# Macaron block: half-step routed FFN, linear attention, half-step routed FFN

A Trainium2 kernel in raw Bass, and a series of changes to it. Each change is traced through the code, then its result is given.

The kernel runs a top-1 routed feed-forward twice (`n` = 0 and 1), with chunked linear attention between. For each `n`, DVE normalises the tiles of `x` into `f`, PE turns `f` and forms affinities, and a chain of DVE instructions, with PE matmuls for the counts and the inverse, turns these into expert counts, slots and row indices. A loop over expert tiles then passes rows through `turn_rows`, `scaled`, `up`, the two `relu` halves on ACT and DVE, `down` and `result`, with two PSUM parities and rings of four row buffers. DVE adds half of `f` and `half_alpha` times the gathered expert rows to `x`. Each engine has its own instruction stream, and counting semaphores, one set per `n` in `FfnSignals`, order them.

## The inputs

The reference program's inputs, by name, type and shape:

~~~text
L0_attn_x: float32 [2, 1024, 128]
L0_attn_qkv_w: float32 [128, 384]
L0_attn_qkv_b: float32 [384]
L0_attn_out_w: float32 [128, 128]
L0_attn_out_b: float32 [128]
L0_attn_proj: float32 [16, 8, 64]
L0_ffn_centroids: float32 [8, 128]
L0_ffn_ln_g: float32 [8, 128]
L0_ffn_ln_b: float32 [8, 128]
L0_ffn_w1: float32 [8, 128, 512]
L0_ffn_b1: float32 [8, 512]
L0_ffn_w2: float32 [8, 512, 128]
L0_ffn_b2: float32 [8, 128]
~~~

## The kernel

This version passes the check below. Parts that the changes do not touch are left out, as marked.

~~~python
from contextlib import ExitStack
import concourse.bass as bass
from concourse import mybir
P = 128
F32 = mybir.dt.float32
I32 = mybir.dt.int32
F32R = mybir.dt.float32r
BF16 = mybir.dt.bfloat16
ALU = mybir.AluOpType
ACT = mybir.ActivationFunctionType
AX_X = mybir.AxisListType.X
LN_EPS = 1e-5
DEN_EPS = 1e-6
class FfnSignals:
    def __init__(self, sem, n):
        self.stats1 = sem(f"stats1_{n}")
        self.aggr1 = sem(f"aggr1_{n}")
        self.dev1 = sem(f"dev1_{n}")
        self.rstd1 = sem(f"rstd1_{n}")
        self.norm1 = sem(f"norm1_{n}")
        self.var2 = sem(f"var2_{n}")
        self.dev2 = sem(f"dev2_{n}")
# ... lines 23 to 29 left out
        self.route = sem(f"route_{n}")
        self.onehot = sem(f"onehot_{n}")
        self.counts = sem(f"counts_{n}")
        self.table = sem(f"table_{n}")
        self.place_hot = sem(f"place_hot_{n}")
        self.inverse = sem(f"inverse_{n}")
        self.sources = sem(f"sources_{n}")
        self.targets = sem(f"targets_{n}")
        self.weights = sem(f"weights_{n}")
        self.rows_turned = sem(f"rows_turned_{n}")
        self.inputs = sem(f"inputs_{n}")
        self.up = sem(f"up_{n}")
        self.relu_act = sem(f"relu_act_{n}")
        self.relu_dve = sem(f"relu_dve_{n}")
        self.down = sem(f"down_{n}")
        self.rows_out = sem(f"rows_out_{n}")
        self.halved = sem(f"halved_{n}")
        self.result = sem(f"result_{n}")
        self.rows_loaded = [sem(f"rows_loaded{r}_{n}") for r in range(4)]
        self.rows_stored = [sem(f"rows_stored{r}_{n}") for r in range(4)]
        self.mix_loaded = [sem(f"mix_loaded{q}_{n}") for q in range(4)]
def macaron_block(nc, x_in, qkv_w, qkv_b, out_w, out_b, proj, centroids, ln_g, ln_b, w1, b1, w2, b2, out):
    B, L, D = x_in.shape
    H, HD, M = proj.shape
    E, _, F = w1.shape
    NT = B * L // P
    FC = F // P
    NS = (B * L + E * (P - 1)) // P
    NB = 4
    PAIRS = H // 2
    CHUNKS = L // P
    GROUPS = CHUNKS // NB
# ... lines 62 to 64 left out
    AGGR = 6
    W1, W2, B2, B1, GG, BB = 0, F, F + FC * P, F + FC * P + D, F + FC * P + D + FC, F + FC * P + D + FC + 1
    REC = BB + 1
    R_B1, R_G, R_B, R_C, R_QB, NR = 0, E * FC, E * FC + E, E * FC + 2 * E, E * FC + 3 * E, E * FC + 3 * E + 2
    xn_rows = nc.dram_tensor("xn_rows", [NT * P, D], F32, kind="Internal").ap()
    ffn_rows = nc.dram_tensor("ffn_rows", [(NT + NS) * P, D], F32, kind="Internal").ap()
    ctx = ExitStack()
    with ctx:
        def sb(name, shape, dt=F32):
            return ctx.enter_context(nc.sbuf_tensor(name, shape, dt))
        def sem(name):
            return ctx.enter_context(nc.semaphore(name))
        psum = ctx.enter_context(nc.psum_tensor("psum", [P, 8, 512], F32))
# ... lines 78 to 222 left out
        block = ctx.enter_context(nc.Block())
        def ring(o):
            return (1 + o) % 4
        def ring_value(i, o):
            return i * 4 + (12 + 16 * ((o + 1) // 4))
        def early(i, o, n):
            return isinstance(i, int) and i + o < n
        LOOP_FROM, LOOP_TO = 5, NS - 2
        WIDE_G = 2 + 2 * PAIRS + 2 * NB
        WIDE_B = GROUPS * WIDE_G - 2
        KEY_ROWS = 1 + 2 * PAIRS
        def wide(b, g, idx):
            return b * WIDE_B + (1 + WIDE_G * g + idx)
        FEATURE_BANKS = 6
        def wide_bank(idx):
            if 1 <= idx <= 2 * PAIRS:
                return (idx + 3) % FEATURE_BANKS
            return (1 + idx) % 2
        def turn_idx(g):
            return WIDE_G - 1 if g < GROUPS - 1 else WIDE_G - 3
        @block.sync
        def _(sp):
            for q in range(NT // NB):
                sp.dma_start(x[:, q * NB:(q + 1) * NB, :],
                             x_in.rearrange("b (t p) d -> p (b t) d", p=P)[:, q * NB:(q + 1) * NB, :]
                             ).then_inc(x_loaded[q], 16)
            sp.wait_ge(small_loaded, 80)
            sp.dma_start(records[:, :, W1:W1 + F], w1.rearrange("e d f -> d e f")).then_inc(experts_loaded, 16)
            sp.dma_start(qkv_sb[:, :], qkv_w).then_inc(attn_loaded, 16)
            sp.dma_start(proj_sb[:, :], proj.rearrange("h d m -> (h d) m")).then_inc(attn_loaded, 16)
            for c in range(FC):
                sp.dma_start(records[:, :, W2 + c * D:W2 + (c + 1) * D],
                              w2[:, c * P:(c + 1) * P, :].rearrange("e p d -> p e d")).then_inc(experts_loaded, 16)
            sp.dma_start(records[:, :, B2:B2 + D],
                          b2.rearrange("(o e) d -> o e d", o=1).broadcast_to([P, E, D])).then_inc(experts_loaded, 16)
            sp.dma_start(v_bias[:, :], qkv_b.rearrange("(a d) -> a d", d=D)[2:3, :].broadcast_to([P, D])
                          ).then_inc(attn_loaded, 16)
            sp.dma_start(outw_sb[:, :], out_w).then_inc(attn_loaded, 16)
            sp.dma_start(out_bias[:, :], out_b.rearrange("(a d) -> a d", a=1).broadcast_to([P, D])
                          ).then_inc(attn_loaded, 16)
            for n in range(2):
                s = ffn[n]
                for q in range(NT // NB):
                    sp.wait_ge(s.norm2, NB * (q + 1))
                    sp.dma_start(xn_rows.rearrange("(t p) d -> p t d", p=P)[:, q * NB:(q + 1) * NB, :],
                                 xn[:, q * NB:(q + 1) * NB, :]).then_inc(s.xn_stored, 16)
                for o in range(-2, 2):
                    sp.wait_ge(s.rows_stored[ring(o)], ring_value(LOOP_TO, o))
                for q in range(NT // NB):
                    sp.dma_start(mix[:, q * NB:(q + 1) * NB, :],
                                 ffn_rows.rearrange("(t p) d -> p t d", p=P)[:, q * NB:(q + 1) * NB, :]
                                 ).then_inc(s.mix_loaded[q], 16)
                if n == 1:
                    for q in range(NT // NB):
                        sp.wait_ge(s.result, NB * (q + 1))
                        sp.dma_start(out.rearrange("b (t p) d -> p (b t) d", p=P)[:, q * NB:(q + 1) * NB, :],
                                     x[:, q * NB:(q + 1) * NB, :]).then_inc(out_stored, 16)
                    sp.wait_ge(out_stored, 16 * (NT // NB))
        @block.gpsimd
        def _(pool):
# ... lines 283 to 296 left out
            nc.gpsimd.iota(first_rank[:, :], pattern=[[-1, E]], base=E, channel_multiplier=0,
                           allow_small_or_imprecise_dtypes=True).then_inc(consts, 1)
            nc.gpsimd.iota(tile_edges[:, :], pattern=[[P, NT]], base=0, channel_multiplier=0,
                           allow_small_or_imprecise_dtypes=True).then_inc(consts, 1)
            nc.gpsimd.iota(slots[:, :], pattern=[[1, NS + 1]], base=0, channel_multiplier=0,
                           allow_small_or_imprecise_dtypes=True).then_inc(consts, 1)
            nc.gpsimd.iota(places[:, :], pattern=[[1, P]], base=0, channel_multiplier=0,
                           allow_small_or_imprecise_dtypes=True).then_inc(consts, 1)
            nc.gpsimd.iota(partition[:, :], pattern=[[0, 1]], base=0, channel_multiplier=1,
                           allow_small_or_imprecise_dtypes=True).then_inc(consts, 1)
            nc.gpsimd.iota(spare_row[:, :], pattern=[[P, NS + 1]], base=NT * P, channel_multiplier=1,
                           allow_small_or_imprecise_dtypes=True).then_inc(consts, 1)
            nc.gpsimd.affine_select(out=head_block[:, :], in_=head_block[:, :], compare_op=ALU.is_ge, fill=0.0,
                                    base=0, pattern=[[-HD, H]], channel_multiplier=1).then_inc(consts, 1)
# ... lines 311 to 330 left out
            for n in range(2):
                s = ffn[n]
                if n == 1:
                    with pool.Fori(0, B) as b:
                        for g in range(GROUPS):
# ... lines 336 to 338 left out
                            for k in range(NB):
                                nc.gpsimd.tensor_tensor(
                                    v_pair[:, g, k, :, 0:18].rearrange("p r (a d) -> p r a d", a=2)[:, :, :, 0:HD],
                                    src[:, k], bias, ALU.add).then_inc(v_ready, 1)
                                flat = v_head[:, g, k, :, :, :].rearrange("p r a w -> p r (a w)")
                                for a in range(2):
                                    nc.gpsimd.tensor_tensor(flat[:, :, 41 * a:41 * a + HD], src[:, k, :, a, :],
                                                            bias[:, :, a, :], ALU.add).then_inc(v_ready, 1)
                pool.wait_ge(s.xn_stored, 16 * (NT // NB))
                pool.wait_ge(s.sources, 1)
                AHEAD = 4
# ... lines 350 to 366 left out
        def _(act):
# ... lines 368 to 374 left out
            def deviation(out_ap, var_ap, signal):
                nc.scalar.activation(out_ap, var_ap, ACT.Sqrt, bias=eps_col[:, 0:1]).then_inc(signal, 1)
            def blocks(q):
                return slice(q * NB, (q + 1) * NB)
            act.wait_ge(filled, 6)
            nc.scalar.activation(warm[:, :], eps_col[:, :], ACT.Sqrt)
            for n in range(2):
                s = ffn[n]
                for step in range(NT // NB + 1):
# ... lines 384 to 391 left out
                    if n == 1 and step == NT // NB - 1:
                        act.wait_ge(s.aggr1, AGGR * (NT // NB + 1))
                        deviation(dev_f[:, :], mv_f[:, 1, :], s.dev1)
                act.wait_ge(s.var2, 2 if n == 0 else 2 * (NT // NB + 1))
                deviation(dev_b[:, :], var_b[:, NB:NB + NT], s.dev2)
                act.wait_ge(s.rstd2, 1)
                for t in range(NT):
                    nc.scalar.activation(xn[:, t, :], f[:, t, :], ACT.Copy, scale=rstd_b[:, t:t + 1]
                                         ).then_inc(s.norm2, 1)
                act.wait_ge(s.route, 1)
                nc.scalar.activation(alpha[:, :], best[:, :], ACT.Sigmoid).then_inc(s.gate, 1)
                def relu(i, o, par):
                    act.wait_ge(s.up, 2 * (i + o) + 1)
                    for c in range(FC // 2):
                        nc.scalar.activation(hid[:, par, c, :], psum[:, 4 + 2 * par, c * P:(c + 1) * P], ACT.Relu,
                                             bias=rec[:, ring(o), B1 + c:B1 + c + 1]).then_inc(s.relu_act, 1)
                def fetch(i, o):
                    at = act.value_load(owner[0:1, bass.ds(i + o, 1)], min_val=0, max_val=(E - 1) * REC)
                    if not early(i, o, 4):
                        act.wait_ge(s.rows_out, i + (o - 3))
                    flat = records[:, :, :].rearrange("p e r -> p (e r)")
                    nc.scalar.activation(rec[:, ring(o), :], flat[:, bass.ds(at, REC)], ACT.Copy
                                         ).then_inc(s.weights, 1)
                if n == 0:
                    act.wait_ge(experts_loaded, 16 * (2 + FC))
                    act.wait_ge(records_ready, 3)
                act.wait_ge(s.table, 1)
                for o in range(-1, 1):
# ... lines 420 to 445 left out
                def keys_rows(b, g, k):
                    if (g, k) != (0, 0):
                        act.wait_ge(stateT_done, b * (CHUNKS - 1) + (NB * g + k))
                    for h in range(2):
                        idx = KEY_ROWS + 2 * k + h
                        act.wait_ge(wide_done, wide(b, g, idx) + 1)
                        nc.scalar.activation(k_rows[:, 4 * h:4 * h + 4, :], psum[:, wide_bank(idx), :], ACT.Copy
                                             ).then_inc(wide_read, 1)
                def heads_turn(b, c):
                    act.wait_ge(heads_turned, b * CHUNKS + (c + 1))
                    nc.scalar.activation(heads_T[:, :], psum[:, 6, 0:P], ACT.Copy).then_inc(heads_T_ready, 1)
                act.wait_ge(b_feat_ready, 1)
                with act.Fori(0, B) as b:
                    for g in range(GROUPS):
                        act.wait_ge(wide_done, wide(b, g, 0) + 1)
                        nc.scalar.activation(v_raw[:, :, :], psum[:, 1, :], ACT.Copy).then_inc(wide_read, 1)
                        for r in range(PAIRS):
                            for a, dst in ((0, qT), (1, kT)):
                                idx = 1 + 2 * r + a
                                act.wait_ge(wide_done, wide(b, g, idx) + 1)
                                nc.scalar.activation(dst[:, r, :], psum[:, wide_bank(idx), :], ACT.Relu,
                                                     bias=b_feat[:, r, a:a + 1]).then_inc(wide_read, 1)
                                if g == 1 and idx == 6:
                                    heads_turn(b, NB * g - 1)
                        act.wait_ge(ffn[1].aggr1, b * (AGGR * GROUPS) + AGGR * (g + 1))
                        deviation(dev_f[:, :], mv_f[:, 1, :], ffn[1].dev1)
                        for k in range(NB):
# ... lines 473 to 481 left out
                                                     ).then_inc(x_high_ready, 1)
                            act.wait_ge(o_done, b * CHUNKS + (c + 1))
                            nc.scalar.activation(o_sb[:, :, :], psum[:, 6, 0:2 * P], ACT.Copy).then_inc(o_read, 1)
                            if k == 1:
                                act.wait_ge(a_aggr, b * (AGGR * GROUPS) + AGGR * (g + 2))
                                deviation(dev_a[:, :], mv_a[:, 1, :], a_dev)
                            if k < NB - 1 or g == GROUPS - 1:
                                heads_turn(b, c)
        @block.tensor
        def _(pe):
            def turn(bank, at, src):
                return nc.tensor.transpose(psum[:, bank, at:at + src.shape[0]], src, ident[0:src.shape[0], 0:src.shape[0]])
            def stay_warm(count):
                for _ in range(count):
                    nc.tensor.matmul(psum[:, 7, 0:P], ident[:, :], ident[:, :], start=True, stop=True)
            pe.wait_ge(consts, 1)
            stay_warm(12)
            pe.wait_ge(small_loaded, 80)
            nc.tensor.transpose(psum[:, 3, 0:NR], rows[:, :], ident[0:NR, 0:NR]).then_inc(cols_psum, 1)
            for n in range(2):
                s = ffn[n]
                def turn_f(q):
                    pe.wait_ge(s.norm1, NB * (q + 1 + n))
                    if q >= 2:
                        pe.wait_ge(s.f_turned_sb, q - 1)
                    for t in range(NB):
                        last = turn(q % 2, t * P, f[:, q * NB + t, :])
                    last.then_inc(s.f_turned, 1)
                def affinity(q):
                    pe.wait_ge(s.f_turned_sb, q + 1)
                    if n == 0 and q == 0:
                        pe.wait_ge(cols_ready, 1)
                    for t in range(q * NB, (q + 1) * NB):
                        last = nc.tensor.matmul(psum[:, 2, t * E:(t + 1) * E], f_turned[:, t, :],
                                                cols[:, R_C:R_C + E], start=True, stop=True)
                    return last
                turn_f(0)
                for q in range(1, NT // NB):
                    if n == 0 or q == 3:
                        affinity(q - 1)
                        stay_warm(0 if n == 0 else 4)
                        turn_f(q)
                    else:
                        turn_f(q)
                        affinity(q - 1)
                last = affinity(NT // NB - 1)
                last.then_inc(s.affinity, 1)
                stay_warm(3)
                if n == 0:
                    pe.wait_ge(consts, 11)
                pe.wait_ge(s.onehot, 1)
                hot = onehot[:, :, :].rearrange("p e t -> p (e t)")
                nc.tensor.matmul(psum[:, 3, 0:E * NT], later[:, :], hot, start=True, stop=True)
                nc.tensor.matmul(psum[:, 3, E * NT:2 * E * NT], ones[:, :], hot, start=True, stop=True
                                 ).then_inc(s.counts, 1)
                stay_warm(14)
                for q in range(NT // NB):
                    pe.wait_ge(s.place_hot, q + 1)
                    for t in range(q * NB, (q + 1) * NB):
                        last = nc.tensor.matmul(psum[:, 2, 0:3 * (NS + 1)], place_hot[:, t, :],
                                                tile_hot[:, t, :, :].rearrange("p a s -> p (a s)"),
                                                start=(t == 0), stop=(t == NT - 1))
                last.then_inc(s.inverse, 1)
                stay_warm(10)
                def turn_rows(i, o, par):
                    pe.wait_ge(s.rows_loaded[ring(o)], ring_value(i, o))
                    turn(par, 0, rows_in[:, ring(o), :]).then_inc(s.rows_turned, 1)
                def up(i, o, par):
                    pe.wait_ge(s.inputs, i + (o + 1))
                    for c in range(FC):
                        last = nc.tensor.matmul(psum[:, 4 + 2 * par + c // 2, (c % 2) * P:(c % 2 + 1) * P],
                                                rec[:, ring(o), W1 + c * P:W1 + (c + 1) * P], lnT[:, par, :],
                                                start=True, stop=True)
                        if c % 2:
                            last.then_inc(s.up, 1)
                def down(i, o, par):
                    pe.wait_ge(s.relu_act, 2 * (i + o) + 2)
                    pe.wait_ge(s.relu_dve, 2 * (i + o) + 2)
                    for c in range(FC):
                        last = nc.tensor.matmul(psum[:, 2 + par, 0:D], hid[:, par, c, :],
                                                rec[:, ring(o), W2 + c * D:W2 + (c + 1) * D],
                                                start=(c == 0), stop=(c == FC - 1))
                    last.then_inc(s.down, 1)
                def tile_step(i, o):
                    up(i, o, (1 + o) % 2)
                    if not (isinstance(i, int) and i + o == NS - 1):
                        turn_rows(i, o + 1, o % 2)
                    if not early(i, o, 1):
                        down(i, o - 1, o % 2)
                pe.wait_ge(s.targets, 1)
# ... lines 572 to 587 left out
                pe.wait_ge(wide_ready, 1)
                wide_flat = proj_wide[:, :, :].rearrange("p h m -> p (h m)")
                for j in range(4):
                    nc.tensor.matmul(psum[:, 4 + j, :], w_turned[:, j // 2, :],
                                     wide_flat[:, (j % 2) * 512:(j % 2 + 1) * 512], start=True, stop=True
                                     ).then_inc(w_feat_psum, 1)
                for r in range(PAIRS):
                    last = nc.tensor.matmul(psum[:, 1, 2 * r:2 * r + 2], wide_flat[:, r * P:(r + 1) * P],
                                            cols[:, R_QB:R_QB + 2], start=True, stop=True)
                last.then_inc(b_feat_psum, 1)
                pe.wait_ge(b_feat_ready, 1)
                pe.wait_ge(w_low_ready, 4)
                stay_warm(16)
                pe.wait_ge(a_norm, NB)
                for t in range(NB):
                    last = turn(0, t * P, xa[:, t, :])
                last.then_inc(wide_done, 1)
                def values(b, g):
                    pe.wait_ge(wide_read, wide(b, g, 0))
                    for k in range(NB):
                        last = nc.tensor.matmul(psum[:, 1, k * P:(k + 1) * P], xaT[:, k, :], qkv_sb[:, 2 * D:3 * D],
                                                start=True, stop=True)
                    last.then_inc(wide_done, 1)
                def features(b, g, r):
                    if r == 0:
                        pe.wait_ge(x_low_ready, b * GROUPS + (g + 1))
                    for a in range(2):
# ... lines 615 to 620 left out
                        for u, (w_part, x_part) in enumerate(parts):
                            last = nc.tensor.matmul(psum[:, wide_bank(idx), :], w_part[:, a, r * P:(r + 1) * P],
                                                    x_part[:, :, :].rearrange("p k t -> p (k t)"),
                                                    start=(u == 0), stop=(u == 2))
                        last.then_inc(wide_done, 1)
                def score(g, k, half):
                    at = slice(k * P, (k + 1) * P)
                    for r in range(4):
                        for a in range(2):
                            last = nc.tensor.matmul(psum[:, 2 + 2 * half + a, r * P:(r + 1) * P],
                                                    kT[64 * a:64 * a + 64, 4 * half + r, at],
                                                    qT[64 * a:64 * a + 64, 4 * half + r, at], start=True, stop=True)
                            if r == 3:
                                last.then_inc(scored, 1)
                def key_rows(b, g, k):
                    for h in range(2):
                        idx = KEY_ROWS + 2 * k + h
                        pe.wait_ge(wide_read, wide(b, g, idx) - 1)
                        for r in range(4):
                            last = turn(wide_bank(idx), r * P, kT[:, 4 * h + r, k * P:(k + 1) * P])
                        last.then_inc(wide_done, 1)
                def turn_next(b, g):
                    idx = turn_idx(g)
                    pe.wait_ge(wide_read, wide(b, g, idx) - 1)
                    pe.wait_ge(a_norm, b * (NB * GROUPS) + NB * (g + 2))
                    for t in range(NB):
                        last = turn(wide_bank(idx), t * P, xa[:, t, :])
                    last.then_inc(wide_done, 1)
# ... lines 649 to 670 left out
                def turn_context(b, c):
                    pe.wait_ge(o_read, b * CHUNKS + (c + 1))
                    for half in range(2):
                        last = turn(6, half * P, o_sb[:, half, :])
                    last.then_inc(o_turned, 1)
                def state_sums(b, g, k):
                    pe.wait_ge(wide_read, wide(b, g, KEY_ROWS + 2 * k + 1) + 1)
                    for half in range(2):
                        for r in range(4):
                            last = nc.tensor.matmul(psum[32 * r:32 * r + 32, 7, half * P:(half + 1) * P],
                                                    v_pair[:, g, k, 4 * half + r, :], k_rows[:, 4 * half + r, :],
                                                    start=True, stop=True)
                    last.then_inc(stateT_done, 1)
                def turn_state(b, c):
                    pe.wait_ge(stateT_added, b * (CHUNKS - 1) + (c + 1))
                    for half in range(2):
                        last = turn(7, half * P, stateT[:, half, :])
                    last.then_inc(state_turned, 1)
                def turn_heads(b, c):
                    pe.wait_ge(heads_ready, b * CHUNKS + (c + 1))
                    turn(6, 0, heads_out[:, :, :, :].rearrange("p r a d -> p (r a d)")).then_inc(heads_turned, 1)
                def project(b, c):
                    pe.wait_ge(heads_T_ready, b * CHUNKS + (c + 1))
                    nc.tensor.matmul(psum[:, 6, 0:D], heads_T[:, :], outw_sb[:, :], start=True, stop=True
                                     ).then_inc(projected, 1)
# ... lines 696 to 733 left out
        def _(dve):
            def norm_stats(source, stats_to, mv, stats_signal, aggr_signal, blocks_before):
# ... lines 736 to 746 left out
                nc.vector.scalar_tensor_tensor(out=halves[:, 3, :], in0=halves[:, 1, :], scalar=0.25,
                                               in1=halves[:, 1, :], op0=ALU.mult, op1=ALU.mult
                                               ).then_inc(aggr_signal, 1)
                nc.vector.tensor_scalar(mv[:, 0, :], halves[:, 0, :], 0.5, None, ALU.mult).then_inc(aggr_signal, 1)
                dve.wait_ge(aggr_signal, steps + 5)
                nc.vector.scalar_tensor_tensor(out=mv[:, 1, :], in0=halves[:, 2, :], scalar=1.0 / D,
                                               in1=halves[:, 3, :], op0=ALU.mult, op1=ALU.add
                                               ).then_inc(aggr_signal, 1)
            def norm_apply(source, dest, mv, dev_, rstd_, dev_signal, rstd_signal, norm_signal, blocks_before):
                dve.wait_ge(dev_signal, blocks_before + 1)
                nc.vector.reciprocal(rstd_, dev_).then_inc(rstd_signal, 1)
                dve.wait_ge(rstd_signal, blocks_before + 1)
                for k in range(NB):
                    nc.vector.tensor_scalar(dest(k), source(k), mv[:, 0, k:k + 1], rstd_[:, k:k + 1],
                                            ALU.subtract, ALU.mult).then_inc(norm_signal, 1)
            def tiles_of(data, first):
                return lambda k: data[:, bass.ds(first + k, 1), :].squeeze(1)
            def variance_of_normed(to, shrunk_, var, rstd_, signal, blocks_before):
                nc.vector.tensor_tensor(shrunk_, var, rstd_, ALU.mult).then_inc(signal, 1)
                dve.wait_ge(signal, blocks_before * 2 + 1)
                nc.vector.tensor_tensor(to, shrunk_, rstd_, ALU.mult).then_inc(signal, 1)
            def second_stats(blocks_before):
                norm_stats(tiles_of(x_all, blocks_before * NB), stats_f, mv_f, ffn[1].stats1, ffn[1].aggr1,
                           blocks_before)
            def second_apply(blocks_before):
                norm_apply(tiles_of(x_all, blocks_before * NB), tiles_of(f_all, blocks_before * NB), mv_f,
                           dev_f[:, :], rstd_f[:, :], ffn[1].dev1, ffn[1].rstd1, ffn[1].norm1, blocks_before)
                variance_of_normed(var_b[:, bass.ds(blocks_before * NB, NB)], shrunk_f[:, :], mv_f[:, 1, :],
                                   rstd_f[:, :], ffn[1].var2, blocks_before)
            for n in range(2):
                s = ffn[n]
                if n == 0:
                    for step in range(NT // NB + 1):
                        if step < NT // NB:
                            q = slice(step * NB, (step + 1) * NB)
                            dve.wait_ge(x_loaded[step], 16)
                            norm_stats(tiles_of(x, step * NB), stats[:, q, :], mv1[:, :, q], s.stats1, s.aggr1, step)
                        if step == 1:
                            dve.wait_ge(cols_psum, 1)
                            nc.vector.tensor_copy(cols[:, :], psum[:, 3, 0:NR]).then_inc(cols_ready, 1)
                        if step > 0:
                            q = slice((step - 1) * NB, step * NB)
                            norm_apply(tiles_of(x, (step - 1) * NB), tiles_of(f, (step - 1) * NB), mv1[:, :, q],
                                       dev[:, q], rstd[:, q], s.dev1, s.rstd1, s.norm1, step - 1)
                    variance_of_normed(var_b[:, NB:NB + NT], shrunk[:, :], mv1[:, 1, :], rstd[:, :], s.var2, 0)
                else:
                    second_stats(NT // NB)
                    second_apply(NT // NB)
                dve.wait_ge(s.norm1, NT if n == 0 else NT + NB)
                for q in range(NT // NB):
                    at = slice(q * NB, (q + 1) * NB)
                    nc.vector.scalar_tensor_tensor(out=x[:, at, :], in0=f[:, at, :], scalar=0.5, in1=x[:, at, :],
                                                   op0=ALU.mult, op1=ALU.add).then_inc(s.halved, 1)
                route = [0]
                def link(ins, count=1):
                    route[0] += count
                    ins.then_inc(s.route, 1)
                    dve.wait_ge(s.route, route[0])
                def over_t(ap, width):
                    return ap.unsqueeze(2).broadcast_to([P, ap.shape[1], width])
                def over_first(ap, count):
                    return ap.unsqueeze(1).broadcast_to([P, count, ap.shape[1]])
                dve.wait_ge(s.dev2, 1)
                nc.vector.reciprocal(rstd_b[:, :], dev_b[:, :]).then_inc(s.rstd2, 1)
                dve.wait_ge(s.affinity, 1)
# ... lines 812 to 815 left out
                link(nc.vector.tensor_tensor(is_best[:, :, :], aff, over_t(best[:, :], E), ALU.is_ge))
                link(nc.vector.tensor_tensor(ranked[:, :, :], is_best[:, :, :], over_first(first_rank[:, :], NT), ALU.mult))
                link(nc.vector.reduce_max(best_rank[:, :], ranked[:, :, :], AX_X))
                nc.vector.tensor_tensor(onehot[:, :, :].rearrange("p e t -> p t e"), ranked[:, :, :],
# ... lines 820 to 825 left out
                link(nc.vector.tensor_tensor_scan(flat(run[:, :, :]), flat(go_on[:, :, :]),
                                                  psum[:, 3, E * NT:2 * E * NT], 0.0, ALU.mult, ALU.add))
                link(nc.vector.tensor_tensor(over[:, :, :], over_t(run[:, :, NT - 1], NT),
                                             over_first(tile_edges[:, :], E), ALU.is_gt))
                nc.vector.reduce_sum(tiles_e[:, 1:1 + E], over[:, :, :], AX_X).then_inc(s.route, 1)
                link(nc.vector.tensor_tensor(flat(rank_at[:, :, :]), psum[:, 3, 0:E * NT], flat(run[:, :, :]),
                                             ALU.add), 2)
                link(nc.vector.tensor_tensor_scan(tiles_upto[:, :], ones[:, 0:1 + E], tiles_e[:, :], 0.0,
                                                  ALU.mult, ALU.add))
                link(nc.vector.scalar_tensor_tensor(out=placed_at[:, :, :], in0=over_t(tiles_upto[:, 0:E], NT),
                                                    scalar=float(P), in1=rank_at[:, :, :],
                                                    op0=ALU.mult, op1=ALU.add))
                link(nc.vector.tensor_tensor(chosen_at[:, :, :], placed_at[:, :, :], onehot[:, :, :], ALU.mult))
                with nc.allow_low_precision("whole numbers below 4096"):
                    link(nc.vector.reduce_sum(pos[:, :], chosen_at[:, :, :].rearrange("p e t -> p t e"), AX_X))
# ... lines 841 to 845 left out
                nc.vector.tensor_scalar(tile_hot[:, :, 1, :], tile_hot[:, :, 0, :], partition[:, 0:1], None,
                                        ALU.mult)
                nc.vector.tensor_tensor(tile_hot[:, :, 2, :], tile_hot[:, :, 0, :],
                                        over_t(tile_edges[:, :], NS + 1), ALU.mult)
                for q in range(NT // NB):
                    nc.vector.tensor_tensor(place_hot[:, q * NB:(q + 1) * NB, :], over_first(places[:, :], NB),
# ... lines 852 to 858 left out
                link(nc.vector.tensor_tensor(passed[:, :, :], over_t(slots[:, :], E), over_first(tiles_upto[:, 1:1 + E], NS + 1), ALU.is_ge))
                link(nc.vector.reduce_sum(owner_f[:, :], passed[:, :, :], AX_X))
                nc.vector.tensor_scalar(owner[:, :], owner_f[:, :], float(E - 1), float(REC), ALU.min, ALU.mult
                                        ).then_inc(s.table, 1)
                link(nc.vector.tensor_tensor(taken_row[:, :], inv[:, 0, :], spare_row[:, :], ALU.mult))
                link(nc.vector.tensor_tensor(empty_row[:, :], spare_row[:, :], taken_row[:, :], ALU.subtract))
                dve.wait_ge(s.sources, 1)
                nc.vector.tensor_tensor(target[:, :], source[:, :], empty_row[:, :], ALU.add).then_inc(s.targets, 1)
                if n == 0:
                    dve.wait_ge(attn_loaded, 80)
                    nc.vector.tensor_tensor(proj_wide[:, :, :], over_first(proj_sb[:, :], H),
                                            over_t(head_block[:, :], M), ALU.mult).then_inc(wide_ready, 1)
                dve.wait_ge(s.gate, 1)
                nc.vector.tensor_scalar(half_alpha[:, :], alpha[:, :], 0.5, None, ALU.mult).then_inc(s.halved, 1)
                def scaled(i, o, par):
                    dve.wait_ge(s.rows_turned, i + (o + 1))
                    dve.wait_ge(s.weights, i + (o + 1))
                    nc.vector.tensor_scalar(lnT[:, par, :], psum[:, par, 0:P], rec[:, ring(o), GG:GG + 1],
                                            rec[:, ring(o), BB:BB + 1], ALU.mult, ALU.add).then_inc(s.inputs, 1)
                def relu(i, o, par):
                    dve.wait_ge(s.up, 2 * (i + o) + 2)
                    for c in range(FC // 2, FC):
                        nc.vector.tensor_scalar(hid[:, par, c, :], psum[:, 5 + 2 * par, (c - 2) * P:(c - 1) * P],
                                                rec[:, ring(o), B1 + c:B1 + c + 1], 0.0, ALU.add, ALU.max
                                                ).then_inc(s.relu_dve, 1)
                def result(i, o, par):
                    dve.wait_ge(s.down, i + (o + 1))
                    if not early(i, o, 4):
                        dve.wait_ge(s.rows_stored[ring(o)], ring_value(i, o - 4))
                    nc.vector.tensor_tensor(rows_out[:, ring(o), :], psum[:, 2 + par, 0:D],
                                            rec[:, ring(o), B2:B2 + D], ALU.add).then_inc(s.rows_out, 1)
                def tile_step(i, o):
                    if not (isinstance(i, int) and i + o == NS - 1):
                        scaled(i, o + 1, o % 2)
                    relu(i, o, (1 + o) % 2)
                    if not early(i, o, 1):
                        result(i, o - 1, o % 2)
# ... lines 896 to 904 left out
                def split_x(fours_before):
                    dve.wait_ge(x_high_ready, fours_before + 1)
                    nc.vector.tensor_tensor(xaT_low[:, :, :].rearrange("p k t -> p (k t)"), psum[:, 0, :],
                                            xaT_high[:, :, :].rearrange("p k t -> p (k t)").bitcast(F32),
                                            ALU.subtract).then_inc(x_low_ready, 1)
                def add_ffn(q):
                    dve.wait_ge(s.mix_loaded[q], 16)
                    for t in range(q * NB, (q + 1) * NB):
                        nc.vector.scalar_tensor_tensor(out=x[:, t, :], in0=mix[:, t, :], scalar=half_alpha[:, t:t + 1],
                                                       in1=x[:, t, :], op0=ALU.mult, op1=ALU.add
                                                       ).then_inc(s.result, 1)
                if n == 0:
                    for j in range(4):
                        dve.wait_ge(w_high_ready, j + 1)
                        at = slice((j % 2) * 512, (j % 2 + 1) * 512)
                        nc.vector.tensor_tensor(w_low[:, j // 2, at], psum[:, 4 + j, :],
                                                w_high[:, j // 2, at].bitcast(F32), ALU.subtract
                                                ).then_inc(w_low_ready, 1)
                dve.wait_ge(s.halved, NT // NB + 1)
                add_ffn(0)
                if n == 0:
# ... lines 926 to 938 left out
                def mask(b, c, quad):
                    dve.wait_ge(scored, b * (4 * CHUNKS) + (4 * c + quad + 1))
                    nc.vector.tensor_tensor(scores[:, c % 2, quad, :, :],
                                            psum[:, 2 + quad, :].rearrange("p (r t) -> p r t", t=P),
                                            over_first(causal[:, :], NB), ALU.mult).then_inc(masked, 1)
                ctx4 = psum[:, 6, 0:2 * P].rearrange("p (r w) -> p r w", w=32)[:, :, 0:18].rearrange(
                    "p r (a w) -> p r a w", a=2)
                def divide(b, c):
                    dve.wait_ge(o_turned, b * CHUNKS + (c + 1))
                    nc.vector.tensor_scalar(den[:, :, :].unsqueeze(3), ctx4[:, :, :, HD:HD + 1], DEN_EPS, None,
                                            ALU.add).then_inc(den_ready, 1)
                    dve.wait_ge(den_ready, b * CHUNKS + (c + 1))
                    nc.vector.reciprocal(inv_den[:, :, :], den[:, :, :]).then_inc(inv_ready, 1)
                    dve.wait_ge(inv_ready, b * CHUNKS + (c + 1))
                    nc.vector.tensor_tensor(heads_out[:, :, :, :], ctx4[:, :, :, 0:HD],
                                            inv_den[:, :, :].unsqueeze(3).broadcast_to([P, PAIRS, 2, HD]),
                                            ALU.mult).then_inc(heads_ready, 1)
                def add_state(b, c):
                    dve.wait_ge(stateT_done, b * (CHUNKS - 1) + (c + 1))
                    sums = psum[:, 7, 0:2 * P].rearrange("p (h m) -> p h m", m=P)
                    if c == 0:
                        nc.vector.tensor_copy(stateT[:, :, :], sums).then_inc(stateT_added, 1)
                    else:
                        dve.wait_ge(stateT_added, b * (CHUNKS - 1) + c)
                        nc.vector.tensor_tensor(stateT[:, :, :], sums, stateT[:, :, :], ALU.add
                                                ).then_inc(stateT_added, 1)
                def split_state(b, c):
                    dve.wait_ge(state_turned, b * (CHUNKS - 1) + (c + 1))
                    dve.wait_ge(state_ready, b * CHUNKS + (c + 1))
                    turned = psum[:, 7, 0:2 * P].rearrange("p (r w) -> p r w", w=32)
                    nc.vector.tensor_copy(state[0:64, :, 0:9], turned[0:64, :, 0:9])
                    nc.vector.tensor_copy(state[64:P, :, 9:18], turned[64:P, :, 9:18]).then_inc(state_ready, 1)
                def add_out(b, c):
                    dve.wait_ge(projected, b * CHUNKS + (c + 1))
                    if c > 0:
                        dve.wait_ge(residual, b * CHUNKS + c)
                    nc.vector.tensor_tensor(proj_out[:, :], psum[:, 6, 0:D], out_bias[:, :], ALU.add
                                            ).then_inc(projected_sb, 1)
                    dve.wait_ge(projected_sb, b * CHUNKS + (c + 1))
                    at = bass.ds(b * CHUNKS + c, 1)
                    nc.vector.tensor_tensor(x[:, at, :], x[:, at, :], proj_out[:, :].unsqueeze(1), ALU.add
                                            ).then_inc(residual, 1)
# ... lines 981 to 1018 left out
_ORDER = ["L0_attn_x", "L0_attn_qkv_w", "L0_attn_qkv_b", "L0_attn_out_w", "L0_attn_out_b", "L0_attn_proj",
          "L0_ffn_centroids", "L0_ffn_ln_g", "L0_ffn_ln_b", "L0_ffn_w1", "L0_ffn_b1", "L0_ffn_w2", "L0_ffn_b2"]
def kernel(**inputs):
# ... lines 1022 to 1027 left out
    for name in _ORDER:
        a = _np.ascontiguousarray(inputs[name])
        arrays[f"in_{name}"] = a
        args.append(nc.dram_tensor(f"in_{name}", a.shape, _mybir.dt.from_np(a.dtype), kind="ExternalInput").ap())
    shape = tuple(inputs["L0_attn_x"].shape)
    out = nc.dram_tensor("out_x", shape, F32, kind="ExternalOutput").ap()
# ... lines 1034 to 1037 left out
~~~

## The check

Each version is built for the chip and then run in the instruction-level simulator with its race detector on. The run must end, and the outputs must be finite and agree with the reference within bounds. A version can fail by a data race (a PSUM bank conflict among them), a semaphore race, a deadlock, NaN or inf, wrong values, a read of memory that it has not written, or a refusal by the build. The simulator fills memory that was never written with NaN and refuses most reads of bytes that still belong to an earlier tile.

## Change 1, to the kernel above

~~~diff
--- before.py
+++ after.py
@@ -491,11 +491,7 @@
         def _(pe):
             def turn(bank, at, src):
                 return nc.tensor.transpose(psum[:, bank, at:at + src.shape[0]], src, ident[0:src.shape[0], 0:src.shape[0]])
-            def stay_warm(count):
-                for _ in range(count):
-                    nc.tensor.matmul(psum[:, 7, 0:P], ident[:, :], ident[:, :], start=True, stop=True)
             pe.wait_ge(consts, 1)
-            stay_warm(12)
             pe.wait_ge(small_loaded, 80)
             nc.tensor.transpose(psum[:, 3, 0:NR], rows[:, :], ident[0:NR, 0:NR]).then_inc(cols_psum, 1)
             for n in range(2):
@@ -519,14 +515,12 @@
                 for q in range(1, NT // NB):
                     if n == 0 or q == 3:
                         affinity(q - 1)
-                        stay_warm(0 if n == 0 else 4)
                         turn_f(q)
                     else:
                         turn_f(q)
                         affinity(q - 1)
                 last = affinity(NT // NB - 1)
                 last.then_inc(s.affinity, 1)
-                stay_warm(3)
                 if n == 0:
                     pe.wait_ge(consts, 11)
                 pe.wait_ge(s.onehot, 1)
@@ -534,7 +528,6 @@
                 nc.tensor.matmul(psum[:, 3, 0:E * NT], later[:, :], hot, start=True, stop=True)
                 nc.tensor.matmul(psum[:, 3, E * NT:2 * E * NT], ones[:, :], hot, start=True, stop=True
                                  ).then_inc(s.counts, 1)
-                stay_warm(14)
                 for q in range(NT // NB):
                     pe.wait_ge(s.place_hot, q + 1)
                     for t in range(q * NB, (q + 1) * NB):
@@ -542,7 +535,6 @@
                                                 tile_hot[:, t, :, :].rearrange("p a s -> p (a s)"),
                                                 start=(t == 0), stop=(t == NT - 1))
                 last.then_inc(s.inverse, 1)
-                stay_warm(10)
                 def turn_rows(i, o, par):
                     pe.wait_ge(s.rows_loaded[ring(o)], ring_value(i, o))
                     turn(par, 0, rows_in[:, ring(o), :]).then_inc(s.rows_turned, 1)
@@ -597,7 +589,6 @@
                 last.then_inc(b_feat_psum, 1)
                 pe.wait_ge(b_feat_ready, 1)
                 pe.wait_ge(w_low_ready, 4)
-                stay_warm(16)
                 pe.wait_ge(a_norm, NB)
                 for t in range(NB):
                     last = turn(0, t * P, xa[:, t, :])
@@ -792,11 +783,6 @@
                 else:
                     second_stats(NT // NB)
                     second_apply(NT // NB)
-                dve.wait_ge(s.norm1, NT if n == 0 else NT + NB)
-                for q in range(NT // NB):
-                    at = slice(q * NB, (q + 1) * NB)
-                    nc.vector.scalar_tensor_tensor(out=x[:, at, :], in0=f[:, at, :], scalar=0.5, in1=x[:, at, :],
-                                                   op0=ALU.mult, op1=ALU.add).then_inc(s.halved, 1)
                 route = [0]
                 def link(ins, count=1):
                     route[0] += count
@@ -868,6 +854,10 @@
                     dve.wait_ge(attn_loaded, 80)
                     nc.vector.tensor_tensor(proj_wide[:, :, :], over_first(proj_sb[:, :], H),
                                             over_t(head_block[:, :], M), ALU.mult).then_inc(wide_ready, 1)
+                for q in range(NT // NB):
+                    at = slice(q * NB, (q + 1) * NB)
+                    nc.vector.scalar_tensor_tensor(out=x[:, at, :], in0=f[:, at, :], scalar=0.5, in1=x[:, at, :],
+                                                   op0=ALU.mult, op1=ALU.add).then_inc(s.halved, 1)
                 dve.wait_ge(s.gate, 1)
                 nc.vector.tensor_scalar(half_alpha[:, :], alpha[:, :], 0.5, None, ALU.mult).then_inc(s.halved, 1)
                 def scaled(i, o, par):
~~~

The change deletes `stay_warm` and every call to it, and moves the update of `x` by half of `f` from before the routing chain to after `proj_wide`, without its wait on `s.norm1`. Two things are to be checked: whether the moved update is ordered after all `norm_apply` writes of `f` by the waits in front of it, and whether no instruction needs what `stay_warm` wrote to PSUM bank 7.

Each DVE write of a tile of `f` in `norm_apply` raises `s.norm1` by one. PE's `turn_f(q)` holds at `pe.wait_ge(s.norm1, NB * (q + 1 + n))`; for the last q that is `NT` when n = 0 and `NT + NB` when n = 1, the counts that the deleted wait asked for. The matmul with `last.then_inc(s.affinity, 1)` is issued behind that wait, and DVE passes `dve.wait_ge(s.affinity, 1)` before the routing chain. The moved loop comes later on DVE, so all of `f` has landed. Its `NT // NB` increments and that of `half_alpha` still make the `NT // NB + 1` awaited.

`stay_warm` wrote `psum[:, 7, 0:P]` with no wait and no increment. The printed readers of bank 7 each have their own producer: `relu` on DVE at par 1 follows `up` through `s.up`, `add_state` follows `state_sums` through `stateT_done`, `split_state` follows `turn_state`, and the `w_low` subtraction at j = 3 follows the `w_feat_psum` matmul. The matmuls among these producers carry `start=True`, which by the Trainium skill's PSUM page overwrites whatever the bits held. Nothing depended on the removed data.

Verdict: it passes the check.

Result: the version passed the check.

## Change 2, to the kernel above

~~~diff
--- before.py
+++ after.py
@@ -534,7 +534,6 @@
                 nc.tensor.matmul(psum[:, 3, 0:E * NT], later[:, :], hot, start=True, stop=True)
                 nc.tensor.matmul(psum[:, 3, E * NT:2 * E * NT], ones[:, :], hot, start=True, stop=True
                                  ).then_inc(s.counts, 1)
-                stay_warm(14)
                 for q in range(NT // NB):
                     pe.wait_ge(s.place_hot, q + 1)
                     for t in range(q * NB, (q + 1) * NB):
@@ -542,7 +541,6 @@
                                                 tile_hot[:, t, :, :].rearrange("p a s -> p (a s)"),
                                                 start=(t == 0), stop=(t == NT - 1))
                 last.then_inc(s.inverse, 1)
-                stay_warm(10)
                 def turn_rows(i, o, par):
                     pe.wait_ge(s.rows_loaded[ring(o)], ring_value(i, o))
                     turn(par, 0, rows_in[:, ring(o), :]).then_inc(s.rows_turned, 1)
@@ -792,11 +790,6 @@
                 else:
                     second_stats(NT // NB)
                     second_apply(NT // NB)
-                dve.wait_ge(s.norm1, NT if n == 0 else NT + NB)
-                for q in range(NT // NB):
-                    at = slice(q * NB, (q + 1) * NB)
-                    nc.vector.scalar_tensor_tensor(out=x[:, at, :], in0=f[:, at, :], scalar=0.5, in1=x[:, at, :],
-                                                   op0=ALU.mult, op1=ALU.add).then_inc(s.halved, 1)
                 route = [0]
                 def link(ins, count=1):
                     route[0] += count
@@ -868,6 +861,10 @@
                     dve.wait_ge(attn_loaded, 80)
                     nc.vector.tensor_tensor(proj_wide[:, :, :], over_first(proj_sb[:, :], H),
                                             over_t(head_block[:, :], M), ALU.mult).then_inc(wide_ready, 1)
+                for q in range(NT // NB):
+                    at = slice(q * NB, (q + 1) * NB)
+                    nc.vector.scalar_tensor_tensor(out=x[:, at, :], in0=f[:, at, :], scalar=0.5, in1=x[:, at, :],
+                                                   op0=ALU.mult, op1=ALU.add).then_inc(s.halved, 1)
                 dve.wait_ge(s.gate, 1)
                 nc.vector.tensor_scalar(half_alpha[:, :], alpha[:, :], 0.5, None, ALU.mult).then_inc(s.halved, 1)
                 def scaled(i, o, par):
~~~

The change removes `stay_warm(14)` and `stay_warm(10)`, and moves the update of `x` by half of `f` to after `proj_wide`, leaving out its wait on `s.norm1`. Two things are to be checked: whether the `place_hot` matmuls and `turn_rows` are ordered by semaphores after earlier reads of their banks, and whether every write of `f` by `norm_apply` is known complete when the moved update reads it.

The `place_hot` matmuls write bank 2, where the affinities lay. DVE reads them as `aff` in the `is_best` instruction, wrapped in `link`, which waits on `s.route` until it completes. `ranked`, `onehot` and `place_hot` follow, and PE holds at `pe.wait_ge(s.onehot, 1)` and `pe.wait_ge(s.place_hot, q + 1)`. `turn_rows` writes banks 0 and 1. Their earlier content, the turned `f`, has been copied out once the last `affinity(q)` passes `pe.wait_ge(s.f_turned_sb, q + 1)`; in the tile loop, `up` awaits the `s.inputs` raised by `scaled` before the next `turn_rows`. The removed matmuls wrote only bank 7 and held no semaphore, so these orders stand; `up` writes bank 7 again at par 1 before DVE's `relu` reads it.

`norm_apply` raises `s.norm1` with each tile of `f`. The last `turn_f` awaits `NB * (q + 1 + n)`, which equals `NT` or `NT + NB`. PE issues the matmul that raises `s.affinity` after it, and DVE passes `dve.wait_ge(s.affinity, 1)` long before `proj_wide`. Every write of `f` is therefore complete at the moved read, and `s.halved` still gets `NT // NB` plus one.

Verdict: it passes the check.

Result: the version passed the check.

## Change 3, on top of change 2

~~~diff
--- before.py
+++ after.py
@@ -595,7 +595,6 @@
                 last.then_inc(b_feat_psum, 1)
                 pe.wait_ge(b_feat_ready, 1)
                 pe.wait_ge(w_low_ready, 4)
-                stay_warm(16)
                 pe.wait_ge(a_norm, NB)
                 for t in range(NB):
                     last = turn(0, t * P, xa[:, t, :])
@@ -861,10 +860,6 @@
                     dve.wait_ge(attn_loaded, 80)
                     nc.vector.tensor_tensor(proj_wide[:, :, :], over_first(proj_sb[:, :], H),
                                             over_t(head_block[:, :], M), ALU.mult).then_inc(wide_ready, 1)
-                for q in range(NT // NB):
-                    at = slice(q * NB, (q + 1) * NB)
-                    nc.vector.scalar_tensor_tensor(out=x[:, at, :], in0=f[:, at, :], scalar=0.5, in1=x[:, at, :],
-                                                   op0=ALU.mult, op1=ALU.add).then_inc(s.halved, 1)
                 dve.wait_ge(s.gate, 1)
                 nc.vector.tensor_scalar(half_alpha[:, :], alpha[:, :], 0.5, None, ALU.mult).then_inc(s.halved, 1)
                 def scaled(i, o, par):
~~~

The change removes `stay_warm(16)` and the loop after `proj_wide` that adds half of `f` to `x` and increments `s.halved`. Two things are to be checked: whether the turns of `xa` into bank 0 are ordered by the waits that remain, and whether the remaining increments of `s.halved` reach the `NT // NB + 1` that is awaited before `add_ffn`.

The turns of `xa` into bank 0 stand behind `pe.wait_ge(b_feat_ready, 1)`, `pe.wait_ge(w_low_ready, 4)` and `pe.wait_ge(a_norm, NB)`. In the printed lines bank 0 was last read by `scaled`, and `up` awaited `s.inputs` for each tile. `stay_warm(16)` wrote bank 7 and held no semaphore, so the turns keep their order.

The version it starts from has only one loop that raises `s.halved` per block, the one behind `proj_wide`, and it is deleted. The single increment left is on the `half_alpha` instruction. For n = 0 DVE runs through the expert loop and the `w_low` subtractions and comes to `dve.wait_ge(s.halved, NT // NB + 1)` with the value 1. In the printed lines only DVE raises this semaphore, and DVE is the engine that waits.

`add_ffn(0)` and all DVE work behind it are never issued. PE passes `w_low_ready` and stands at `pe.wait_ge(a_norm, NB)`, since the normalisation it counts lies behind DVE's halt. PE then raises no `wide_done`, on which ACT's attention loop waits. The lost half of `f` in `x` is a second fault, but the run stops before any `out` is stored.

Verdict: it deadlocks.

Result: the version deadlocked.

~~~text
DeadlockException: Deadlock detected!
simulate(): machine quiescent with 28 timeline(s) still parked — deadlock:
  core 0 I-1734: parked on DeviceAcquire { device: Engine { engine: PE, component: WAIT_STAGE }, role: OTHER, parts: DeviceParts { mask: 65535, mode: 0 } }
  core 0 I-1734: parked on SemWait { wait: SyncWait { sync_type: semaphore, id: 215, ant_name: Some("a_norm"), wait_mode: sem_ge_imm, wait_value: Some(4), wait_reg: None }, receive_overhead_ns: 29 }
  core 0 I-1735: parked on DeviceAcquire { device: Engine { engine: PE, component: WAIT_STAGE }, role: OTHER, parts: DeviceParts { mask: 65535, mode: 0 } }
  core 0 I-1736: parked on DeviceAcquire { device: Engine { engine: PE, component: WAIT_STAGE }, role: OTHER, parts: DeviceParts { mask: 65535, mode: 0 } }
[cut]
~~~
